# A change to a kernel

A Trainium2 kernel in Tile for eight cores. Each change is traced through the code before it is run; then its result is given, and at the end why.

## The inputs

From the reference program:

~~~python
kernel_name = 'mk_adaln_ffn_d2_seqx_r8_296993'
~~~

The reference program's inputs, by name, type and shape, before any split over the cores:

~~~text
x: bfloat16 [32, 32, 512]
cond_128: bfloat16 [32, 128]
fside_S_0: bfloat16 [32]
L0_cond_weight: bfloat16 [32, 8, 9]
L0_cond_c_weight: bfloat16 [32, 128]
L0_ffn_w_gate: bfloat16 [8, 170, 64]
L0_ffn_w_up: bfloat16 [8, 170, 64]
L0_ffn_w_down: bfloat16 [8, 64, 170]
L1_cond_W0: bfloat16 [128, 128]
L1_cond_b0: bfloat16 [128]
L1_cond_W1: bfloat16 [128, 128]
L1_cond_b1: bfloat16 [128]
L1_cond_W2: bfloat16 [128, 8]
L1_cond_b2: bfloat16 [8]
L1_cond_weight: bfloat16 [8, 32, 32, 1]
L1_cond_bias_k: bfloat16 [8, 32]
L1_ffn_gate_w: bfloat16 [32, 512]
L1_ffn_expert_w: bfloat16 [32, 512, 512]
L1_ffn_expert_b: bfloat16 [32, 512]
~~~

## The kernel

This version passes the check below.

~~~python
import numpy as np
import ml_dtypes
from concourse import bass, mybir
F32 = mybir.dt.float32
BF = mybir.dt.bfloat16
U32 = mybir.dt.uint32
AF = mybir.ActivationFunctionType
ALU = mybir.AluOpType
AX = mybir.AxisListType
ET = mybir.EngineType
GROUPS = [list(range(8))]
CAP = 32
NW = 8 * 170 * 64
def input_shard_spec():
    ax = ("core_a", "core_b", "hbm")
    pair = ("core_a", "core_b")
    return {
        "x": (ax, None, None),
        "cond_128": (ax, None),
        "L0_ffn_w_gate": (pair, "hbm", None),
        "L0_ffn_w_up": (pair, "hbm", None),
        "L0_ffn_w_down": (pair, None, "hbm"),
    }
def _signs():
    tr = [(1, 2, 3), (1, 4, 5), (1, 7, 6), (2, 4, 6), (2, 5, 7), (3, 4, 7), (3, 6, 5)]
    s = np.zeros((8, 8), np.float32)
    s[0, :] = 1.0
    for i in range(1, 8):
        s[i, i] = 1.0
        s[i, 0] = -1.0
    for a, b, c in tr:
        for p, q, r in ((a, b, c), (b, c, a), (c, a, b)):
            s[q, r] = 1.0
            s[p, r] = -1.0
    return s
S = _signs()
def _variants():
    out = []
    for a in range(4):
        pats, idx = [], []
        for k in range(8):
            p = (S[2 * a, k], S[2 * a + 1, k])
            if p not in pats:
                pats.append(p)
            idx.append(pats.index(p))
        out.append((pats, idx))
    return out
VAR = _variants()
_COLS = {}
def _pack(name, parts):
    at, cols = 0, []
    for n, v in parts.items():
        v = np.asarray(v, np.float32)
        _COLS[n] = (name, at, at + v.shape[1])
        at += v.shape[1]
        cols.append(v)
    return np.concatenate(cols, 1).astype(ml_dtypes.bfloat16)
def _consts():
    p = np.arange(128)
    sg = np.zeros((128, 16))
    for a in range(4):
        for v, (s0, s1) in enumerate(VAR[a][0]):
            sg[:64, a * 4 + v] = s0
            sg[64:, a * 4 + v] = s1
    second = {
        "sgn": sg,
        "pm": np.broadcast_to(np.array([-1.0, 1.0, -1.0, 1.0])[None, :], (128, 4)),
        "m32": p[:, None] // 32 == np.arange(4)[None, :],
        "dI": p[:, None] % 32 == np.arange(32)[None, :],
        "io0": np.broadcast_to(np.arange(0, 32)[None, :], (128, 32)),
        "io1": np.broadcast_to(np.arange(1, 33)[None, :], (128, 32)),
    }
    third = {"krep": np.arange(8)[:, None] == np.arange(256)[None, :] // 32}
    return _pack("c2", second), _pack("c3", third)
def _down_blocks(i, kap):
    j0 = i & 1
    want = [(j0, S[i, 2 * kap]), (1 - j0, S[i, 2 * kap + 1])]
    have = [(0, 1), (1, 1), (0, -1), (1, -1), (0, 1), (1, 1), (0, -1)]
    for f in range(7):
        for l in range(f + 1, 7):
            if have[f] == want[0] and have[l] == want[1]:
                return f, l + 1, l - f
    raise AssertionError
def kernel(tc, ins, outs):
    nc = tc.nc
    out = outs[0]
    V, A, G, T, SY = nc.vector, nc.scalar, nc.gpsimd, nc.tensor, nc.sync
    c2, c3 = _consts()
    t2 = nc.inline_tensor(c2, name="consts2")
    t3 = nc.inline_tensor(c3, name="consts3")
    with tc.sbuf_pool(name="sb", bufs=1) as sb, tc.psum_pool(name="ps", bufs=8) as ps:
        def pt(shape=(128, 512), dt=F32):
            return ps.tile(list(shape), dt, name="pt", tag="pt")
        def ptb():
            return pt((128, 1024), BF)
        def st(shape, dt=BF, name=None):
            return sb.tile(list(shape), dt, name=name)
        C2 = st([128, c2.shape[1]], name="C2")
        C3 = st([8, c3.shape[1]], name="C3")
        tiles = {"c2": C2, "c3": C3}
        K = {n: tiles[w][:, a:b] for n, (w, a, b) in _COLS.items()}
        wgu = st([85, 2, 3, 64], name="wgu")
        wd = st([128, 85], name="wd")
        xp = st([128, 520], name="xp")
        wcv = st([8, 32, 9], name="wcv")
        cd = st([4, 128], name="cd")
        ccw = st([32, 128], name="ccw")
        fs = st([1, 32], name="fs")
        W0 = st([128, 128], name="W0")
        W1 = st([128, 128], name="W1")
        W2 = st([128, 8], name="W2")
        b0 = st([1, 128], name="b0")
        b1 = st([1, 128], name="b1")
        b2 = st([1, 8], name="b2")
        wc = st([128, 2, 32], name="wc")
        bk = st([8, 32], name="bk")
        gw = st([32, 512], name="gw")
        eb = st([32, 512], name="eb")
        SY.dma_start(out=wgu[:, 0, 0:2, :], in_=ins["L0_ffn_w_gate"].rearrange("j o d -> o j d"))
        A.dma_start(out=wgu[:, 1, 0:2, :], in_=ins["L0_ffn_w_up"].rearrange("j o d -> o j d"))
        SY.dma_start(out=wd[:], in_=ins["L0_ffn_w_down"].rearrange("j d h -> (j d) h"))
        A.dma_start(out=wcv[:], in_=ins["L0_cond_weight"].rearrange("o c t -> c o t"))
        SY.dma_start(out=cd[:], in_=ins["cond_128"][:, :])
        A.dma_start(out=ccw[:], in_=ins["L0_cond_c_weight"][:, :])
        SY.dma_start(out=W0[:], in_=ins["L1_cond_W0"][:, :])
        SY.dma_start(out=b0[:], in_=ins["L1_cond_b0"][:].unsqueeze(0))
        SY.dma_start(out=xp[:, 4:516], in_=ins["x"].rearrange("n c l -> (n c) l"))
        SY.dma_start(out=W1[:], in_=ins["L1_cond_W1"][:, :])
        SY.dma_start(out=b1[:], in_=ins["L1_cond_b1"][:].unsqueeze(0))
        SY.dma_start(out=fs[:], in_=ins["fside_S_0"][:].unsqueeze(0))
        SY.dma_start(out=C2[:], in_=t2[:, :])
        SY.dma_start(out=W2[:], in_=ins["L1_cond_W2"][:, :])
        SY.dma_start(out=b2[:], in_=ins["L1_cond_b2"][:].unsqueeze(0))
        SY.dma_start(out=C3[:], in_=t3[:, :])
        SY.dma_start(out=bk[:], in_=ins["L1_cond_bias_k"][:, :])
        SY.dma_start(out=wc[:], in_=ins["L1_cond_weight"].rearrange("(h k) o i u -> (k o) h (i u)", h=2))
        SY.dma_start(out=gw[:], in_=ins["L1_ffn_gate_w"][:, :])
        SY.dma_start(out=eb[:], in_=ins["L1_ffn_expert_b"][:, :])
        ew = [st([128, 4, 512], name=f"ew{e}") for e in range(4)]
        pid = SY.partition_id()
        onest = st([128, 128], name="onest")
        G.memset(onest[:], 1.0)
        masks = {}
        def mask(name, rows, src, pattern, op, base, mult):
            if name not in masks:
                masks[name] = st([rows, 128], name=name)
            G.affine_select(
                out=masks[name][:], in_=src, pattern=pattern, compare_op=op, fill=0.0, base=base, channel_multiplier=mult
            )
            K[name] = masks[name][:]
        mask("ident", 128, onest[:], [[1, 128]], ALU.is_equal, 0, -1)
        mask("rep8", 8, onest[0:8, :], [[0, 16], [1, 8]], ALU.is_equal, 0, -1)
        mask("m8", 128, onest[:], [[-8, 16], [0, 8]], ALU.is_ge, 0, 1)
        mask("m8", 128, K["m8"], [[8, 16], [0, 8]], ALU.is_ge, 7, -1)
        mask("tri", 128, onest[:], [[1, 128]], ALU.is_ge, 0, -1)
        with tc.manual_schedule(engines={ET.PE, ET.Activation, ET.DVE}):
            _body(tc, nc, ins, out, locals())
def _body(tc, nc, ins, out, env):
    V, A, G, T, SY = nc.vector, nc.scalar, nc.gpsimd, nc.tensor, nc.sync
    sb, st, pt, ptb, K = env["sb"], env["st"], env["pt"], env["ptb"], env["K"]
    ident, iot0, iot1 = K["ident"], K["io0"], K["io1"]
    wgu, wd, xp, wcv = env["wgu"], env["wd"], env["xp"], env["wcv"]
    cd, ccw, fs, W0, W1, W2 = (env[n] for n in ("cd", "ccw", "fs", "W0", "W1", "W2"))
    b0, b1, b2, wc, bk, gw, eb, ew = (env[n] for n in ("b0", "b1", "b2", "wc", "bk", "gw", "eb", "ew"))
    warm = st([128, 512], name="warm")
    V.memset(warm[:], 0.0)
    halves = st([128, 128], F32, name="halves")
    V.memset(halves[:], 0.5 / NW)
    acc = st([128, 3], F32, name="acc")
    V.memset(acc[:], 0.0)
    ones = env["onest"][:]
    hT = st([128, 8, 2, 128], name="hT")
    D = st([128, 8, 448], name="D")
    V.memset(hT[64:128].rearrange("p k q f -> p (k q f)").bitcast(F32), 0.0)
    V.memset(D[64:128].rearrange("p r f -> p (r f)").bitcast(F32), 0.0)
    V.memset(xp[:, 0:4], 0.0)
    V.memset(xp[:, 516:520], 0.0)
    dum = st([128, 2], F32, name="dum")
    A.activation(dum[:, 0:1], halves[:, 0:1], AF.Gelu)
    def busy(n):
        p = pt()
        for _ in range(n):
            T.matmul(p[:], lhsT=warm[:, 0:128], rhs=warm[:], start=True, stop=True)
    busy(8)
    for m in range(2):
        V.tensor_reduce(
            acc[0:85, m : m + 1], wgu[:, m, 0:2, :].rearrange("p j d -> p (j d)"), axis=AX.X, op=ALU.add, apply_absolute_value=True
        )
    V.tensor_reduce(acc[:, 2:3], wd[:], axis=AX.X, op=ALU.add, apply_absolute_value=True)
    accs = st([128, 8, 3], F32, name="accs")
    with tc.collective(replica_groups=GROUPS, shared_outs=[accs[:]], sems=1) as cc:
        inc = cc.remote_dma_broadcast_einops(accs[:], acc[:], remote_sem=cc.sems[0], repeat="R p f -> S p R f")
        cc.wait_inc(cc.sems[0], inc, acquire=[accs[:]])
    A.copy(wgu[:, :, 2, :], wgu[:, :, 0, :])
    p = ptb()
    pv = p[:, 0 : 4 * 86].rearrange("p (g c) -> p g c", c=86)
    for m in range(2):
        for par in range(2):
            T.transpose(
                pv[:, par * 2 + m, 0:85], wgu[:, m, par : par + 2, :].rearrange("p j d -> p (j d)"), ident[0:85, 0:85]
            )
    ur = st([128, 4, 85], name="ur")
    A.copy(ur[:], pv[:, :, 0:85])
    p = ptb()
    T.transpose(p[0:85, 0:128], wd[:], ident)
    dr = st([85, 128], name="dr")
    A.copy(dr[:], p[0:85, 0:128])
    wt = st([128, 9, 128], name="wt")
    wv = wcv[:].rearrange("c o t -> c t o")
    def conv_w(t0, n):
        p = pt()
        T.matmul(
            p[:, 0 : n * 128],
            lhsT=K["rep8"][0:8, :],
            rhs=wv[:, t0 : t0 + n, :].unsqueeze(2).to_broadcast([8, n, 4, 32]),
            start=True,
            stop=True,
        )
        V.tensor_tensor(
            wt[:, t0 : t0 + n, :],
            p[:, 0 : n * 128].rearrange("p (t f) -> p t f", t=n),
            K["m8"].unsqueeze(1).to_broadcast([128, n, 128]),
            ALU.mult,
        )
    conv_w(0, 4)
    p = ptb()
    T.transpose(p[:, 0:4], cd[:], ident[0:4, 0:4])
    T.transpose(p[:, 4:36], ccw[:], ident[0:32, 0:32])
    cT = st([128, 36], name="cT")
    A.copy(cT[:], p[:, 0:36])
    cr = st([128, 4, 32], name="cr")
    G.tensor_tensor(
        cr[:],
        cT[:, 0:4].unsqueeze(2).to_broadcast([128, 4, 32]),
        cT[:, 4:36].unsqueeze(1).to_broadcast([128, 4, 32]),
        ALU.mult,
    )
    G.tensor_tensor(cr[0:1], cr[0:1], fs[:].unsqueeze(1).to_broadcast([1, 4, 32]), ALU.add)
    p = pt()
    T.matmul(p[:, 0:24], lhsT=halves[:], rhs=accs[:].rearrange("p r f -> p (r f)"), start=True, stop=True)
    s2 = st([128, 3], F32, name="s2")
    V.tensor_reduce(s2[:], p[:, 0:24].rearrange("p (r f) -> p f r", f=3), axis=AX.X, op=ALU.add)
    ns2 = st([128, 3], F32, name="ns2")
    V.tensor_scalar(ns2[:], s2[:], -1.0, None, ALU.mult)
    hi = st([128, 4, 85], name="hi")
    us = st([128, 4, 85], name="us")
    urm = ur[:].rearrange("p (r m) o -> p m r o", m=2)
    him = hi[:].rearrange("p (r m) o -> p m r o", m=2)
    usm = us[:].rearrange("p (r m) o -> p m r o", m=2)
    for m in range(2):
        V.tensor_scalar(him[:, m], urm[:, m], s2[:, m : m + 1], None, ALU.is_gt)
        V.scalar_tensor_tensor(usm[:, m], urm[:, m], ns2[:, m : m + 1], him[:, m], ALU.is_lt, ALU.subtract)
    p = pt()
    T.matmul(p[:, 0:4], lhsT=W0[:], rhs=cT[:, 0:4], start=True, stop=False)
    T.matmul(p[:, 0:4], lhsT=b0[:], rhs=ones[0:1, 0:4], start=False, stop=True)
    h1 = st([128, 4], name="h1")
    A.activation(h1[:], p[:, 0:4], AF.Gelu)
    conv_w(4, 4)
    conv_w(8, 1)
    hd = st([85, 128], name="hd")
    td = st([85, 128], name="td")
    ds = st([85, 512], name="ds")
    V.tensor_scalar(hd[:], dr[:], s2[0:85, 2:3], None, ALU.is_gt)
    V.scalar_tensor_tensor(td[:], dr[:], ns2[0:85, 2:3], hd[:], ALU.is_lt, ALU.subtract)
    G.tensor_tensor(
        ds[:].rearrange("p (v f) -> p v f", v=4),
        td[:].unsqueeze(1).to_broadcast([85, 4, 128]),
        K["pm"][0:85, :].unsqueeze(2).to_broadcast([85, 4, 128]),
        ALU.mult,
    )
    U = st([128, 8, 340], name="U")
    with tc.collective(replica_groups=GROUPS, shared_outs=[U[:], D[:]], sems=2) as cc:
        inc = cc.remote_dma_broadcast_einops(
            U[:], us[:].rearrange("p g o -> p (g o)"), remote_sem=cc.sems[0], repeat="R p f -> S p R f"
        )
        inc2 = cc.remote_dma_broadcast_einops(D[0:85], ds[:, 0:448], remote_sem=cc.sems[1], repeat="R p f -> S p R f")
        cc.wait_inc(cc.sems[0], inc, acquire=[U[:]])
        cc.wait_inc(cc.sems[1], inc2, acquire=[D[:]])
    SY, pid = nc.sync, env["pid"]
    for e in range(4):
        G.tensor_copy(ew[e][0:1, 0, 0:1], D[0:1, 0, 0:1])
        SY.dma_start(
            out=ew[e][:],
            in_=ins["L1_ffn_expert_w"][bass.ds(pid * 4 + e, 1), :, :].rearrange("e (c p) d -> p (e c) d", p=128),
        )
    xs = st([128, 4, 4, 128], name="xs")
    crf = cr[:].rearrange("p n c -> p (n c)")
    sgf = st([128, 16], F32, name="sgf")
    V.tensor_copy(sgf[:], K["sgn"])
    def conv(a, on_act):
        p = pt()
        for t in range(9):
            T.matmul(p[:, 0:128], lhsT=xp[:, a * 128 + t : a * 128 + t + 128], rhs=wt[:, t, :], start=(t == 0), stop=False)
        T.matmul(p[:, 0:128], lhsT=ones, rhs=crf, start=False, stop=True)
        nv = len(VAR[a][0])
        if on_act:
            for v in range(nv):
                A.activation(xs[:, a, v, :], p[:, 0:128], AF.Copy, scale=sgf[:, a * 4 + v : a * 4 + v + 1])
        else:
            V.tensor_tensor(
                xs[:, a, 0:nv, :],
                p[:, 0:128].unsqueeze(1).to_broadcast([128, nv, 128]),
                K["sgn"][:, a * 4 : a * 4 + nv].unsqueeze(2).to_broadcast([128, nv, 128]),
                ALU.mult,
            )
    p = pt()
    T.matmul(p[:, 0:4], lhsT=W1[:], rhs=h1[:], start=True, stop=False)
    T.matmul(p[:, 0:4], lhsT=b1[:], rhs=ones[0:1, 0:4], start=False, stop=True)
    h2 = st([128, 4], name="h2")
    A.activation(h2[:], p[:, 0:4], AF.Gelu)
    conv(0, False)
    p = pt()
    T.matmul(p[0:4, 0:8], lhsT=h2[:], rhs=W2[:], start=True, stop=False)
    T.matmul(p[0:4, 0:8], lhsT=ones[0:1, 0:4], rhs=b2[:], start=False, stop=True)
    sm = st([4, 8], F32, name="sm")
    sv = st([4, 4], F32, name="sv")
    V.tensor_reduce(sv[:, 0:1], p[0:4, 0:8], axis=AX.X, op=ALU.max, negate=True)
    A.activation(sm[:], p[0:4, 0:8], AF.Exp, bias=sv[:, 0:1], accum_out=sv[:, 1:2])
    A.activation(dum[:, 1:2], halves[:, 0:1], AF.Silu)
    conv(1, False)
    V.reciprocal(sv[:, 2:3], sv[:, 1:2])
    att = st([4, 8], name="att")
    V.tensor_scalar(att[:], sm[:], sv[:, 2:3], None, ALU.mult)
    conv(2, False)
    conv(3, True)
    nsg = st([128, 1], F32, name="nsg")
    fin = st([128, 1], F32, name="fin")
    V.tensor_scalar(nsg[:], s2[:, 0:1], -2.0, None, ALU.mult)
    V.scalar_tensor_tensor(fin[:], s2[:, 1:2], -4.0, s2[:, 2:3], ALU.mult, ALU.mult)
    h = st([128, 8, 2, 85], name="h")
    U5 = U[:].rearrange("p (b h) (q f) -> p b h q f", h=2, q=2)
    def gate_up(k):
        p = pt()
        for a in range(4):
            m = (2 * a) ^ k
            T.matmul(
                p[:, 0:340],
                lhsT=xs[:, a, VAR[a][1][k], :],
                rhs=U5[:, m // 2, :, m % 2, :],
                start=(a == 0),
                stop=(a == 3),
            )
        p4 = p[:, 0:340].rearrange("p (h m o) -> p h m o", h=2, m=2)
        sl = sb.tile([128, 2, 85], F32, name="sl", tag="sl", bufs=3)
        A.activation(sl[:], p4[:, :, 0, :], AF.Silu, scale=nsg[:, 0:1])
        V.tensor_tensor(h[:, k], p4[:, :, 1, :], sl[:], ALU.mult)
    def h_t(k):
        p = ptb()
        for q in range(2):
            T.transpose(p[0:85, q * 128 : (q + 1) * 128], h[:, k, q, :], ident)
        dst = hT[0:85, k, :, :].rearrange("p q f -> p (q f)")
        if k % 2 == 0:
            A.copy(dst, p[0:85, 0:256])
        else:
            V.tensor_copy(dst, p[0:85, 0:256])
    gate_up(0)
    p = ptb()
    T.transpose(p[0:8, 0:4], att[:], ident[0:4, 0:4])
    attT = st([8, 4], name="attT")
    V.tensor_copy(attT[:], p[0:8, 0:4])
    gate_up(1)
    R = st([8, 4, 32], name="R")
    V.tensor_tensor(
        R[:],
        attT[:].unsqueeze(2).to_broadcast([8, 4, 32]),
        bk[:].unsqueeze(1).to_broadcast([8, 4, 32]),
        ALU.mult,
    )
    Rm = R[:].rearrange("p n o -> p (n o)")
    p = pt()
    for hf in range(2):
        T.matmul(p[:, hf * 4 : hf * 4 + 4], lhsT=K["krep"][:, hf * 128 : hf * 128 + 128], rhs=attT[:], start=True, stop=True)
    E = st([128, 8, 32], name="E")
    V.tensor_tensor(
        E[:],
        p[:, 0:8].unsqueeze(2).to_broadcast([128, 8, 32]),
        K["dI"].unsqueeze(1).to_broadcast([128, 8, 32]),
        ALU.mult,
    )
    gate_up(2)
    h_t(0)
    gate_up(3)
    h_t(1)
    p = pt()
    for hf in range(2):
        T.matmul(
            p[:, 0:32],
            lhsT=E[:, hf * 4 : hf * 4 + 4, :].rearrange("p n o -> p (n o)"),
            rhs=wc[:, hf, :],
            start=(hf == 0),
            stop=(hf == 1),
        )
    BT = st([128, 4, 32], name="BT")
    V.tensor_tensor(
        BT[:],
        p[:, 0:32].unsqueeze(1).to_broadcast([128, 4, 32]),
        K["m32"].unsqueeze(2).to_broadcast([128, 4, 32]),
        ALU.mult,
    )
    gate_up(4)
    h_t(2)
    gT = st([128, 4, 32], name="gT")
    p = ptb()
    for c in range(4):
        T.transpose(p[:, c * 32 : c * 32 + 32], gw[:, c * 128 : (c + 1) * 128], ident[0:32, 0:32])
    T.transpose(p[:, 128:256], BT[:].rearrange("p n i -> p (n i)"), ident)
    B = st([128, 128], name="B")
    V.tensor_copy(gT[:].rearrange("p c e -> p (c e)"), p[:, 0:128])
    V.tensor_copy(B[:], p[:, 128:256])
    Bm = B[:]
    gate_up(5)
    h_t(3)
    p = pt()
    T.matmul(p[:, 0:1], lhsT=Rm, rhs=ones[0:8, 0:1], start=True, stop=True)
    ab = st([128, 1], F32, name="ab")
    V.tensor_copy(ab[:], p[:, 0:1])
    gate_up(6)
    h_t(4)
    gate_up(7)
    h_t(5)
    D4 = D[:].rearrange("p (b h) (v f) -> p b h v f", h=2, v=7)
    accd = [pt() for _ in range(4)]
    def down(kap, i):
        f, l, stp = _down_blocks(i, kap)
        for q in range(2):
            T.matmul(
                accd[kap][:, 0:128],
                lhsT=hT[:, i, q, :],
                rhs=D4[:, (i >> 1) ^ kap, q, f:l:stp, :],
                start=(i == 0 and q == 0),
                stop=(i == 7 and q == 1),
            )
    for i in range(4):
        down(0, i)
    h_t(6)
    for i in range(4):
        down(1, i)
    for i in range(4, 6):
        down(0, i)
    h_t(7)
    for i in range(4, 6):
        down(1, i)
    down(0, 6)
    down(1, 6)
    down(0, 7)
    down(1, 7)
    x1 = st([128, 512], F32, name="x1")
    y1 = st([128, 512], F32, name="y1")
    x1b = st([128, 512], name="x1b")
    x2T = st([128, 4, 128], name="x2T")
    x2 = st([128, 512], name="x2")
    pm = pt()
    p2 = pt()
    T.matmul(pm[:], lhsT=ones[0:8, :], rhs=Rm.unsqueeze(1).to_broadcast([8, 4, 128]), start=True, stop=True)
    def resid(c):
        cs = slice(c * 128, c * 128 + 128)
        V.scalar_tensor_tensor(x1b[:, cs], accd[c][:, 0:128], fin[:, 0:1], xp[:, 4 + c * 128 : 132 + c * 128], ALU.mult, ALU.add)
    def mix(c):
        cs = slice(c * 128, c * 128 + 128)
        T.matmul(pm[:, cs], lhsT=x1b[:, cs], rhs=Bm, start=False, stop=True, skip_group_check=True)
        A.copy(x2T[:, c], pm[:, cs])
    def rest(c):
        cs = slice(c * 128, c * 128 + 128)
        A.activation(y1[:, cs], accd[c][:, 0:128], AF.Copy, scale=fin[:, 0:1])
        G.tensor_tensor(x1[:, cs], y1[:, cs], xp[:, 4 + c * 128 : 132 + c * 128], ALU.add)
    resid(0)
    resid(1)
    for i in range(8):
        down(2, i)
    mix(0)
    mix(1)
    rest(0)
    rest(1)
    resid(2)
    for i in range(8):
        down(3, i)
    mix(2)
    resid(3)
    rest(2)
    T.matmul(p2[:, 0:384], lhsT=Bm, rhs=x1b[:, 0:384], start=True, stop=True)
    mix(3)
    pl = pt()
    for c in range(4):
        T.matmul(pl[:, 0:32], lhsT=x2T[:, c, :], rhs=gT[:, c, :], start=(c == 0), stop=(c == 3))
    T.matmul(p2[:, 384:512], lhsT=Bm, rhs=x1b[:, 384:512], start=True, stop=True, skip_group_check=True)
    A.activation(x2[:], p2[:], AF.Identity, bias=ab[:, 0:1])
    rest(3)
    WT = [st([128, 4, 512], name=f"WT{e}") for e in range(4)]
    def expert_t(e, c2, eng):
        p = ptb()
        for c in range(2):
            for oc in range(4):
                T.transpose(
                    p[:, c * 512 + oc * 128 : c * 512 + oc * 128 + 128],
                    ew[e][:, oc, (c2 * 2 + c) * 128 : (c2 * 2 + c + 1) * 128],
                    ident,
                )
        dst = WT[e][:, c2 * 2 : c2 * 2 + 2, :].rearrange("p c f -> p (c f)")
        if eng is V:
            V.tensor_copy(dst, p[:])
        else:
            A.copy(dst, p[:])
    expert_t(0, 0, A)
    mx = st([128, 8], F32, name="mx")
    mi = st([128, 8], U32, name="mi")
    V.max(mx[:], pl[:, 0:32])
    V.max_index(mi[:], mx[:], pl[:, 0:32])
    oe = st([128, 2, 32], name="oe")
    V.tensor_tensor(
        oe[:],
        iot0.unsqueeze(1).to_broadcast([128, 2, 32]),
        mi[:, 0:2].unsqueeze(2).to_broadcast([128, 2, 32]),
        ALU.is_equal,
    )
    pp = pt()
    T.matmul(pp[:, 0:32], lhsT=K["tri"], rhs=oe[:, 0, :], start=True, stop=False)
    T.matmul(pp[:, 0:32], lhsT=K["tri"], rhs=oe[:, 1, :], start=False, stop=True)
    msk = st([128, 32], name="msk")
    V.tensor_tensor(msk[:], oe[:, 0, :], oe[:, 1, :], ALU.add)
    pos = st([128, 32], name="pos")
    V.tensor_tensor(pos[:], pp[:, 0:32], msk[:], ALU.mult)
    P = st([128, 2, 8, 2, CAP], name="P")
    posv = pos[:].rearrange("p (s h e) -> p h s e", h=2, e=2)
    def slots(eng, hf):
        eng.tensor_tensor(
            P[:, hf],
            iot1.unsqueeze(1).unsqueeze(1).to_broadcast([128, 8, 2, CAP]),
            posv[:, hf].unsqueeze(3).to_broadcast([128, 8, 2, CAP]),
            ALU.is_equal,
        )
    slots(V, 0)
    slots(V, 1)
    expert_t(0, 1, A)
    XS = [st([128, 8, 4, 64], name=f"XS{i}") for i in range(2)]
    XG = [st([128, 8, 256], name=f"XG{i}") for i in range(2)]
    def gather(hf, c, eng):
        p = pt()
        T.matmul(
            p[:],
            lhsT=x2[:, c * 128 : (c + 1) * 128],
            rhs=P[:, hf].rearrange("p s e q -> p (s e q)"),
            start=True,
            stop=True,
        )
        src = p[:].rearrange("p (s f) -> p s f", s=8)
        if eng is V:
            V.tensor_copy(XS[hf][:, :, c, :], src)
        else:
            A.copy(XS[hf][:, :, c, :], src)
    gather(0, 0, A)
    gather(0, 1, A)
    gather(0, 2, V)
    gather(0, 3, A)
    gather(1, 0, V)
    gather(1, 1, A)
    gather(1, 2, V)
    gather(1, 3, A)
    with tc.collective(replica_groups=GROUPS, shared_outs=[XG[0][:], XG[1][:]], sems=2) as cc:
        incs = [
            cc.remote_dma_broadcast_einops(
                XG[i][:], XS[i][:].rearrange("p s c f -> p s (c f)"), remote_sem=cc.sems[i], rearrange="R P S F -> S P R F"
            )
            for i in range(2)
        ]
        for i in range(2):
            cc.wait_inc(cc.sems[i], incs[i], acquire=[XG[i][:]])
    p = pt()
    T.matmul(p[:, 0:32], lhsT=ones, rhs=msk[:], start=True, stop=True)
    key = st([128, 32], F32, name="key")
    V.scalar_tensor_tensor(key[:], p[:, 0:32], 32.0, iot0, ALU.mult, ALU.add)
    kmx = st([128, 8], F32, name="kmx")
    kix = st([128, 8], U32, name="kix")
    kov = st([128, 8], U32, name="kov")
    V.max(kmx[:], key[:])
    V.max_index(kix[:], kmx[:], key[:])
    V.tensor_scalar(kov[:], kmx[:], float((CAP + 1) * 32), None, ALU.is_ge)
    df = st([128, 4], F32, name="df")
    cwt = st([128, 32], name="cwt")
    tw = st([128, 32], name="tw")
    V.tensor_tensor(df[:, 0:1], mx[:, 0:1], mx[:, 1:2], ALU.subtract)
    A.activation(df[:, 1:2], df[:, 0:1], AF.Tanh, scale=0.5)
    expert_t(1, 0, A)
    expert_t(1, 1, V)
    V.tensor_scalar(df[:, 2:3], df[:, 1:2], 0.5, 0.5, ALU.mult, ALU.add)
    V.tensor_scalar(df[:, 3:4], df[:, 1:2], -0.5, 0.5, ALU.mult, ALU.add)
    V.tensor_scalar(tw[:], oe[:, 0, :], df[:, 2:3], None, ALU.mult)
    V.scalar_tensor_tensor(cwt[:], oe[:, 1, :], df[:, 3:4], tw[:], ALU.mult, ALU.add)
    Pw = st([128, 8, 2, 2, CAP], name="Pw")
    cwv = cwt[:].rearrange("p (s h e) -> p h s e", h=2, e=2)
    for hf in range(2):
        G.tensor_tensor(Pw[:, :, hf], P[:, hf], cwv[:, hf].unsqueeze(3).to_broadcast([128, 8, 2, CAP]), ALU.mult)
    XR = st([128, 2, 4, 4, 8, 16], name="XR")
    def relay(hf, c):
        V.tensor_copy(XR[:, hf, c], XG[hf][:, :, c * 64 : c * 64 + 64].rearrange("p r (g s) -> p g r s", s=16))
    def ffn(pf, hf, g, c, c0, n):
        T.matmul(
            pf[:, 0:n],
            lhsT=XR[:, hf, c, g].rearrange("p r s -> p (r s)"),
            rhs=WT[hf * 2 + g // 2][:, c, c0 : c0 + n],
            start=(c == 0),
            stop=(c == 3),
        )
    YA = st([128, 4, 512], name="YA")
    YB = [st([128, 4, 256], name=f"YB{i}") for i in range(2)]
    Z = st([128, 8, 512], name="Z")
    PT = st([128, 8, 128], name="PT")
    cwT = st([32, 128], name="cwT")
    pa = [pt() for _ in range(4)]
    for c in range(4):
        relay(0, c)
        for g in range(4):
            ffn(pa[g], 0, g, c, 0, 512)
    for g in range(4):
        if g % 2 == 0:
            A.copy(YA[:, g, :], pa[g][:])
        else:
            V.tensor_copy(YA[:, g, :], pa[g][:])
    expert_t(2, 0, A)
    expert_t(2, 1, V)
    expert_t(3, 0, A)
    expert_t(3, 1, V)
    for c in range(4):
        relay(1, c)
    for i in range(2):
        for g in range(4):
            p = pt()
            for c in range(4):
                ffn(p, 1, g, c, i * 256, 256)
            if g % 2 == 0:
                A.copy(YB[i][:, g, :], p[:, 0:256])
            else:
                V.tensor_copy(YB[i][:, g, :], p[:, 0:256])
    ret = "R (S s) g f -> S (g s) R f"
    zs = [Z[0:64], Z[64:128, :, 0:256], Z[64:128, :, 256:512]]
    with tc.collective(replica_groups=GROUPS, shared_outs=[Z[:]], sems=3) as cc:
        incs = [
            cc.remote_dma_broadcast_einops(z, y[:], remote_sem=cc.sems[i], rearrange=ret)
            for i, (z, y) in enumerate(zip(zs, (YA, YB[0], YB[1])))
        ]
        for i, z in enumerate(zs):
            cc.wait_inc(cc.sems[i], incs[i], acquire=[z])
    own = {ET.PE, ET.Activation, ET.DVE, ET.SP}
    flag = nc.values_load(kov[0:1, 0:1], engines=own, min_val=0, max_val=1)
    with tc.If(flag > 0):
        _overflow(tc, nc, ins, env, x1, x2T, cwt, pos, kix, kov, kmx)
    p = ptb()
    for c in range(8):
        T.transpose(p[:, c * 128 : (c + 1) * 128], Pw[:, c].rearrange("p h e q -> p (h e q)"), ident)
    A.copy(PT[:, 0:4].rearrange("p c f -> p (c f)"), p[:, 0:512])
    V.tensor_copy(PT[:, 4:8].rearrange("p c f -> p (c f)"), p[:, 512:1024])
    p = ptb()
    T.transpose(p[0:32, 0:128], cwt[:], ident)
    V.tensor_copy(cwT[:], p[0:32, 0:128])
    pc = [pt() for _ in range(2)]
    res = [st([128, 256], name=f"res{i}") for i in range(2)]
    every = [st([128, 8, 256], name=f"every{i}") for i in range(2)]
    for i in range(2):
        hs = slice(i * 256, i * 256 + 256)
        T.matmul(pc[i][:, 0:256], lhsT=cwT[:], rhs=eb[:, hs], start=True, stop=False)
    for i in range(2):
        hs = slice(i * 256, i * 256 + 256)
        for c in range(8):
            T.matmul(pc[i][:, 0:256], lhsT=PT[:, c, :], rhs=Z[:, c, hs], start=False, stop=(c == 7))
        V.tensor_tensor(res[i][:], pc[i][:, 0:256], x1[:, hs], ALU.add)
    with tc.collective(replica_groups=GROUPS, shared_outs=[every[0][:], every[1][:]], sems=2) as cc:
        incs = [
            cc.remote_dma_broadcast_einops(every[i][:], res[i][:], remote_sem=cc.sems[i], repeat="R p f -> S p R f")
            for i in range(2)
        ]
        for i in range(2):
            cc.wait_inc(cc.sems[i], incs[i], acquire=[every[i][:]])
    ov = out.rearrange("(r n) c l -> (n c) r l", r=8)
    for i in range(2):
        SY.dma_start(out=ov[:, :, i * 256 : i * 256 + 256], in_=every[i][:])
def _overflow(tc, nc, ins, env, x1, x2T, cwt, pos, kix, kov, kmx):
    V, A, T, SY = nc.vector, nc.scalar, nc.tensor, nc.sync
    sb, st, pt, ptb, K = env["sb"], env["st"], env["pt"], env["ptb"], env["K"]
    left = st([128, 32], F32, name="left")
    V.scalar_tensor_tensor(left[:], pos[:], float(CAP) + 0.5, cwt[:], ALU.is_gt, ALU.mult)
    kif = st([128, 8], F32, name="kif")
    V.tensor_copy(kif[:], kix[:])
    sel = st([128, 32], F32, name="sel")
    wj = st([128, 1], F32, name="wj")
    we = st([128, 4, 512], name="we")
    weT = st([128, 4, 512], name="weT")
    for j in range(256 // (CAP + 1)):
        e = nc.values_load(kix[0:1, j : j + 1], engines={ET.SP}, min_val=0, max_val=31)
        SY.dma_start(
            out=we[:], in_=ins["L1_ffn_expert_w"][bass.ds(e, 1), :, :].rearrange("e (c p) d -> p (e c) d", p=128)
        )
        V.tensor_scalar(sel[:], K["io0"], kif[:, j : j + 1], None, ALU.is_equal)
        V.tensor_tensor(sel[:], sel[:], left[:], ALU.mult)
        V.tensor_reduce(wj[:], sel[:], axis=AX.X, op=ALU.add)
        for c2 in range(2):
            p = ptb()
            for c in range(2):
                for oc in range(4):
                    o = c * 512 + oc * 128
                    T.transpose(p[:, o : o + 128], we[:, oc, (c2 * 2 + c) * 128 : (c2 * 2 + c + 1) * 128], K["ident"])
            A.copy(weT[:, c2 * 2 : c2 * 2 + 2, :].rearrange("p c f -> p (c f)"), p[:])
        p = pt()
        for c in range(4):
            T.matmul(p[:], lhsT=x2T[:, c, :], rhs=weT[:, c, :], start=(c == 0), stop=(c == 3))
        V.scalar_tensor_tensor(x1[:], p[:], wj[:, 0:1], x1[:], ALU.mult, ALU.add)
~~~

## The check

Each version is built for the chip and then run in the instruction-level simulator with its race detector on. The run must end, and the outputs must be finite and agree with the reference within bounds. A version can fail by a data race, a semaphore race, a deadlock, NaN or inf, wrong values, a read of memory that it has not written, or a refusal by the build. The simulator fills memory that was never written with NaN and refuses most reads of bytes that still belong to an earlier tile. Tile gives a tile its slot at its first write; tiles of one tag take their slots in the order in which the code first writes them, while other ready work may be reordered; a deadlock over slots is found when the kernel is built.

## Change 1, to the kernel above

~~~diff
--- before.py
+++ after.py
@@ -4,6 +4,7 @@
 F32 = mybir.dt.float32
 BF = mybir.dt.bfloat16
 U32 = mybir.dt.uint32
+I32 = mybir.dt.int32
 AF = mybir.ActivationFunctionType
 ALU = mybir.AluOpType
 AX = mybir.AxisListType
@@ -88,6 +89,7 @@
     c2, c3 = _consts()
     t2 = nc.inline_tensor(c2, name="consts2")
     t3 = nc.inline_tensor(c3, name="consts3")
+    tz = nc.inline_tensor(np.zeros((43, 3584), ml_dtypes.bfloat16), name="zeros")
     with tc.sbuf_pool(name="sb", bufs=1) as sb, tc.psum_pool(name="ps", bufs=8) as ps:
         def pt(shape=(128, 512), dt=F32):
             return ps.tile(list(shape), dt, name="pt", tag="pt")
@@ -121,7 +123,7 @@
         SY.dma_start(out=wd[:], in_=ins["L0_ffn_w_down"].rearrange("j d h -> (j d) h"))
         A.dma_start(out=wcv[:], in_=ins["L0_cond_weight"].rearrange("o c t -> c o t"))
         SY.dma_start(out=cd[:], in_=ins["cond_128"][:, :])
-        A.dma_start(out=ccw[:], in_=ins["L0_cond_c_weight"][:, :])
+        SY.dma_start(out=ccw[:], in_=ins["L0_cond_c_weight"][:, :])
         SY.dma_start(out=W0[:], in_=ins["L1_cond_W0"][:, :])
         SY.dma_start(out=b0[:], in_=ins["L1_cond_b0"][:].unsqueeze(0))
         SY.dma_start(out=xp[:, 4:516], in_=ins["x"].rearrange("n c l -> (n c) l"))
@@ -136,6 +138,8 @@
         SY.dma_start(out=wc[:], in_=ins["L1_cond_weight"].rearrange("(h k) o i u -> (k o) h (i u)", h=2))
         SY.dma_start(out=gw[:], in_=ins["L1_ffn_gate_w"][:, :])
         SY.dma_start(out=eb[:], in_=ins["L1_ffn_expert_b"][:, :])
+        D = st([128, 8, 448], name="D")
+        SY.dma_start(out=D[85:128].rearrange("p r f -> p (r f)"), in_=tz[:, :])
         ew = [st([128, 4, 512], name=f"ew{e}") for e in range(4)]
         pid = SY.partition_id()
         onest = st([128, 128], name="onest")
@@ -169,10 +173,8 @@
     acc = st([128, 3], F32, name="acc")
     V.memset(acc[:], 0.0)
     ones = env["onest"][:]
-    hT = st([128, 8, 2, 128], name="hT")
-    D = st([128, 8, 448], name="D")
+    hT, D = st([128, 8, 2, 128], name="hT"), env["D"]
     V.memset(hT[64:128].rearrange("p k q f -> p (k q f)").bitcast(F32), 0.0)
-    V.memset(D[64:128].rearrange("p r f -> p (r f)").bitcast(F32), 0.0)
     V.memset(xp[:, 0:4], 0.0)
     V.memset(xp[:, 516:520], 0.0)
     dum = st([128, 2], F32, name="dum")
@@ -191,6 +193,25 @@
     with tc.collective(replica_groups=GROUPS, shared_outs=[accs[:]], sems=1) as cc:
         inc = cc.remote_dma_broadcast_einops(accs[:], acc[:], remote_sem=cc.sems[0], repeat="R p f -> S p R f")
         cc.wait_inc(cc.sems[0], inc, acquire=[accs[:]])
+    wt = st([128, 9, 128], name="wt")
+    wv = wcv[:].rearrange("c o t -> c t o")
+    def conv_w(t0, n, on_dve):
+        p = pt()
+        T.matmul(
+            p[:, 0 : n * 128],
+            lhsT=K["rep8"][0:8, :],
+            rhs=wv[:, t0 : t0 + n, :].unsqueeze(2).to_broadcast([8, n, 4, 32]),
+            start=True,
+            stop=True,
+        )
+        src = p[:, 0 : n * 128].rearrange("p (t f) -> p t f", t=n)
+        m8 = K["m8"].unsqueeze(1).to_broadcast([128, n, 128])
+        if on_dve:
+            V.tensor_tensor(wt[:, t0 : t0 + n, :], src, m8, ALU.mult)
+        else:
+            A.copy(wt[:, t0 : t0 + n, :], src)
+            G.tensor_tensor(wt[:, t0 : t0 + n, :], wt[:, t0 : t0 + n, :], m8, ALU.mult)
+    conv_w(0, 4, True)
     A.copy(wgu[:, :, 2, :], wgu[:, :, 0, :])
     p = ptb()
     pv = p[:, 0 : 4 * 86].rearrange("p (g c) -> p g c", c=86)
@@ -205,24 +226,7 @@
     T.transpose(p[0:85, 0:128], wd[:], ident)
     dr = st([85, 128], name="dr")
     A.copy(dr[:], p[0:85, 0:128])
-    wt = st([128, 9, 128], name="wt")
-    wv = wcv[:].rearrange("c o t -> c t o")
-    def conv_w(t0, n):
-        p = pt()
-        T.matmul(
-            p[:, 0 : n * 128],
-            lhsT=K["rep8"][0:8, :],
-            rhs=wv[:, t0 : t0 + n, :].unsqueeze(2).to_broadcast([8, n, 4, 32]),
-            start=True,
-            stop=True,
-        )
-        V.tensor_tensor(
-            wt[:, t0 : t0 + n, :],
-            p[:, 0 : n * 128].rearrange("p (t f) -> p t f", t=n),
-            K["m8"].unsqueeze(1).to_broadcast([128, n, 128]),
-            ALU.mult,
-        )
-    conv_w(0, 4)
+    conv_w(4, 4, False)
     p = ptb()
     T.transpose(p[:, 0:4], cd[:], ident[0:4, 0:4])
     T.transpose(p[:, 4:36], ccw[:], ident[0:32, 0:32])
@@ -255,8 +259,7 @@
     T.matmul(p[:, 0:4], lhsT=b0[:], rhs=ones[0:1, 0:4], start=False, stop=True)
     h1 = st([128, 4], name="h1")
     A.activation(h1[:], p[:, 0:4], AF.Gelu)
-    conv_w(4, 4)
-    conv_w(8, 1)
+    conv_w(8, 1, True)
     hd = st([85, 128], name="hd")
     td = st([85, 128], name="td")
     ds = st([85, 512], name="ds")
@@ -285,30 +288,25 @@
         )
     xs = st([128, 4, 4, 128], name="xs")
     crf = cr[:].rearrange("p n c -> p (n c)")
-    sgf = st([128, 16], F32, name="sgf")
-    V.tensor_copy(sgf[:], K["sgn"])
-    def conv(a, on_act):
+    def conv(a):
         p = pt()
         for t in range(9):
             T.matmul(p[:, 0:128], lhsT=xp[:, a * 128 + t : a * 128 + t + 128], rhs=wt[:, t, :], start=(t == 0), stop=False)
         T.matmul(p[:, 0:128], lhsT=ones, rhs=crf, start=False, stop=True)
         nv = len(VAR[a][0])
-        if on_act:
-            for v in range(nv):
-                A.activation(xs[:, a, v, :], p[:, 0:128], AF.Copy, scale=sgf[:, a * 4 + v : a * 4 + v + 1])
-        else:
-            V.tensor_tensor(
-                xs[:, a, 0:nv, :],
-                p[:, 0:128].unsqueeze(1).to_broadcast([128, nv, 128]),
-                K["sgn"][:, a * 4 : a * 4 + nv].unsqueeze(2).to_broadcast([128, nv, 128]),
-                ALU.mult,
-            )
+        V.tensor_tensor(
+            xs[:, a, 0:nv, :],
+            p[:, 0:128].unsqueeze(1).to_broadcast([128, nv, 128]),
+            K["sgn"][:, a * 4 : a * 4 + nv].unsqueeze(2).to_broadcast([128, nv, 128]),
+            ALU.mult,
+        )
     p = pt()
     T.matmul(p[:, 0:4], lhsT=W1[:], rhs=h1[:], start=True, stop=False)
     T.matmul(p[:, 0:4], lhsT=b1[:], rhs=ones[0:1, 0:4], start=False, stop=True)
     h2 = st([128, 4], name="h2")
     A.activation(h2[:], p[:, 0:4], AF.Gelu)
-    conv(0, False)
+    busy(4)
+    conv(0)
     p = pt()
     T.matmul(p[0:4, 0:8], lhsT=h2[:], rhs=W2[:], start=True, stop=False)
     T.matmul(p[0:4, 0:8], lhsT=ones[0:1, 0:4], rhs=b2[:], start=False, stop=True)
@@ -317,12 +315,12 @@
     V.tensor_reduce(sv[:, 0:1], p[0:4, 0:8], axis=AX.X, op=ALU.max, negate=True)
     A.activation(sm[:], p[0:4, 0:8], AF.Exp, bias=sv[:, 0:1], accum_out=sv[:, 1:2])
     A.activation(dum[:, 1:2], halves[:, 0:1], AF.Silu)
-    conv(1, False)
+    conv(1)
     V.reciprocal(sv[:, 2:3], sv[:, 1:2])
     att = st([4, 8], name="att")
     V.tensor_scalar(att[:], sm[:], sv[:, 2:3], None, ALU.mult)
-    conv(2, False)
-    conv(3, True)
+    conv(2)
+    conv(3)
     nsg = st([128, 1], F32, name="nsg")
     fin = st([128, 1], F32, name="fin")
     V.tensor_scalar(nsg[:], s2[:, 0:1], -2.0, None, ALU.mult)
@@ -449,16 +447,21 @@
     x1b = st([128, 512], name="x1b")
     x2T = st([128, 4, 128], name="x2T")
     x2 = st([128, 512], name="x2")
-    pm = pt()
+    pms = [pt() for _ in range(3)]
     p2 = pt()
-    T.matmul(pm[:], lhsT=ones[0:8, :], rhs=Rm.unsqueeze(1).to_broadcast([8, 4, 128]), start=True, stop=True)
+    for b, n in enumerate((256, 128, 128)):
+        T.matmul(pms[b][:, 0:n], lhsT=ones[0:8, :], rhs=Rm.unsqueeze(1).to_broadcast([8, n // 128, 128]), start=True, stop=True)
     def resid(c):
         cs = slice(c * 128, c * 128 + 128)
         V.scalar_tensor_tensor(x1b[:, cs], accd[c][:, 0:128], fin[:, 0:1], xp[:, 4 + c * 128 : 132 + c * 128], ALU.mult, ALU.add)
     def mix(c):
         cs = slice(c * 128, c * 128 + 128)
-        T.matmul(pm[:, cs], lhsT=x1b[:, cs], rhs=Bm, start=False, stop=True, skip_group_check=True)
-        A.copy(x2T[:, c], pm[:, cs])
+        b, o = (0, c * 128) if c < 2 else (c - 1, 0)
+        T.matmul(pms[b][:, o : o + 128], lhsT=x1b[:, cs], rhs=Bm, start=False, stop=True, skip_group_check=True)
+        if c == 1:
+            A.copy(x2T[:, 0:2].rearrange("p c f -> p (c f)"), pms[0][:, 0:256])
+        elif c > 1:
+            A.copy(x2T[:, c], pms[b][:, 0:128])
     def rest(c):
         cs = slice(c * 128, c * 128 + 128)
         A.activation(y1[:, cs], accd[c][:, 0:128], AF.Copy, scale=fin[:, 0:1])
@@ -486,7 +489,7 @@
     A.activation(x2[:], p2[:], AF.Identity, bias=ab[:, 0:1])
     rest(3)
     WT = [st([128, 4, 512], name=f"WT{e}") for e in range(4)]
-    def expert_t(e, c2, eng):
+    def expert_t(e, c2):
         p = ptb()
         for c in range(2):
             for oc in range(4):
@@ -495,12 +498,15 @@
                     ew[e][:, oc, (c2 * 2 + c) * 128 : (c2 * 2 + c + 1) * 128],
                     ident,
                 )
+        return e, c2, p
+    def expert_c(held, eng):
+        e, c2, p = held
         dst = WT[e][:, c2 * 2 : c2 * 2 + 2, :].rearrange("p c f -> p (c f)")
         if eng is V:
             V.tensor_copy(dst, p[:])
         else:
             A.copy(dst, p[:])
-    expert_t(0, 0, A)
+    expert_c(expert_t(0, 0), A)
     mx = st([128, 8], F32, name="mx")
     mi = st([128, 8], U32, name="mi")
     V.max(mx[:], pl[:, 0:32])
@@ -528,9 +534,10 @@
             posv[:, hf].unsqueeze(3).to_broadcast([128, 8, 2, CAP]),
             ALU.is_equal,
         )
+    kmx = st([128, 8], F32, name="kmx")
     slots(V, 0)
+    V.max(kmx[:], pp[:, 0:32])
     slots(V, 1)
-    expert_t(0, 1, A)
     XS = [st([128, 8, 4, 64], name=f"XS{i}") for i in range(2)]
     XG = [st([128, 8, 256], name=f"XG{i}") for i in range(2)]
     def gather(hf, c, eng):
@@ -564,31 +571,15 @@
         ]
         for i in range(2):
             cc.wait_inc(cc.sems[i], incs[i], acquire=[XG[i][:]])
-    p = pt()
-    T.matmul(p[:, 0:32], lhsT=ones, rhs=msk[:], start=True, stop=True)
-    key = st([128, 32], F32, name="key")
-    V.scalar_tensor_tensor(key[:], p[:, 0:32], 32.0, iot0, ALU.mult, ALU.add)
-    kmx = st([128, 8], F32, name="kmx")
-    kix = st([128, 8], U32, name="kix")
-    kov = st([128, 8], U32, name="kov")
-    V.max(kmx[:], key[:])
-    V.max_index(kix[:], kmx[:], key[:])
-    V.tensor_scalar(kov[:], kmx[:], float((CAP + 1) * 32), None, ALU.is_ge)
-    df = st([128, 4], F32, name="df")
-    cwt = st([128, 32], name="cwt")
-    tw = st([128, 32], name="tw")
-    V.tensor_tensor(df[:, 0:1], mx[:, 0:1], mx[:, 1:2], ALU.subtract)
-    A.activation(df[:, 1:2], df[:, 0:1], AF.Tanh, scale=0.5)
-    expert_t(1, 0, A)
-    expert_t(1, 1, V)
-    V.tensor_scalar(df[:, 2:3], df[:, 1:2], 0.5, 0.5, ALU.mult, ALU.add)
-    V.tensor_scalar(df[:, 3:4], df[:, 1:2], -0.5, 0.5, ALU.mult, ALU.add)
-    V.tensor_scalar(tw[:], oe[:, 0, :], df[:, 2:3], None, ALU.mult)
-    V.scalar_tensor_tensor(cwt[:], oe[:, 1, :], df[:, 3:4], tw[:], ALU.mult, ALU.add)
-    Pw = st([128, 8, 2, 2, CAP], name="Pw")
-    cwv = cwt[:].rearrange("p (s h e) -> p h s e", h=2, e=2)
-    for hf in range(2):
-        G.tensor_tensor(Pw[:, :, hf], P[:, hf], cwv[:, hf].unsqueeze(3).to_broadcast([128, 8, 2, CAP]), ALU.mult)
+    over = int(np.float32(CAP + 1).view(np.int32))
+    flag = nc.values_load(kmx[127:128, 0:1].bitcast(I32), engines={ET.PE, ET.Activation, ET.DVE, ET.SP})
+    with tc.If(flag >= over):
+        _overflow(tc, nc, ins, env, x1, x2T, oe, mx, msk, pos)
+    held = [expert_t(0, 1), expert_t(1, 0), expert_t(1, 1)]
+    expert_c(held[0], V)
+    expert_c(held[1], A)
+    expert_c(held[2], V)
+    held = [expert_t(2, 0), expert_t(2, 1), expert_t(3, 0)]
     XR = st([128, 2, 4, 4, 8, 16], name="XR")
     def relay(hf, c):
         V.tensor_copy(XR[:, hf, c], XG[hf][:, :, c * 64 : c * 64 + 64].rearrange("p r (g s) -> p g r s", s=16))
@@ -610,15 +601,21 @@
         relay(0, c)
         for g in range(4):
             ffn(pa[g], 0, g, c, 0, 512)
+    cwt = _weights(nc, st, oe, mx, "")
+    Pw = st([128, 8, 2, 2, CAP], name="Pw")
+    cwv = cwt[:].rearrange("p (s h e) -> p h s e", h=2, e=2)
+    for hf in range(2):
+        G.tensor_tensor(Pw[:, :, hf], P[:, hf], cwv[:, hf].unsqueeze(3).to_broadcast([128, 8, 2, CAP]), ALU.mult)
+    held.append(expert_t(3, 1))
+    expert_c(held[0], A)
+    expert_c(held[1], V)
+    expert_c(held[2], A)
     for g in range(4):
-        if g % 2 == 0:
+        if g % 2 == 1:
             A.copy(YA[:, g, :], pa[g][:])
         else:
             V.tensor_copy(YA[:, g, :], pa[g][:])
-    expert_t(2, 0, A)
-    expert_t(2, 1, V)
-    expert_t(3, 0, A)
-    expert_t(3, 1, V)
+    expert_c(held[3], V)
     for c in range(4):
         relay(1, c)
     for i in range(2):
@@ -639,10 +636,6 @@
         ]
         for i, z in enumerate(zs):
             cc.wait_inc(cc.sems[i], incs[i], acquire=[z])
-    own = {ET.PE, ET.Activation, ET.DVE, ET.SP}
-    flag = nc.values_load(kov[0:1, 0:1], engines=own, min_val=0, max_val=1)
-    with tc.If(flag > 0):
-        _overflow(tc, nc, ins, env, x1, x2T, cwt, pos, kix, kov, kmx)
     p = ptb()
     for c in range(8):
         T.transpose(p[:, c * 128 : (c + 1) * 128], Pw[:, c].rearrange("p h e q -> p (h e q)"), ident)
@@ -652,6 +645,7 @@
     T.transpose(p[0:32, 0:128], cwt[:], ident)
     V.tensor_copy(cwT[:], p[0:32, 0:128])
     pc = [pt() for _ in range(2)]
+    busy(6)
     res = [st([128, 256], name=f"res{i}") for i in range(2)]
     every = [st([128, 8, 256], name=f"every{i}") for i in range(2)]
     for i in range(2):
@@ -672,9 +666,30 @@
     ov = out.rearrange("(r n) c l -> (n c) r l", r=8)
     for i in range(2):
         SY.dma_start(out=ov[:, :, i * 256 : i * 256 + 256], in_=every[i][:])
-def _overflow(tc, nc, ins, env, x1, x2T, cwt, pos, kix, kov, kmx):
+def _weights(nc, st, oe, mx, name):
+    V, A = nc.vector, nc.scalar
+    df = st([128, 4], F32, name="df" + name)
+    cwt = st([128, 32], name="cwt" + name)
+    tw = st([128, 32], name="tw" + name)
+    V.tensor_tensor(df[:, 0:1], mx[:, 0:1], mx[:, 1:2], ALU.subtract)
+    A.activation(df[:, 1:2], df[:, 0:1], AF.Tanh, scale=0.5)
+    V.tensor_scalar(df[:, 2:3], df[:, 1:2], 0.5, 0.5, ALU.mult, ALU.add)
+    V.tensor_scalar(df[:, 3:4], df[:, 1:2], -0.5, 0.5, ALU.mult, ALU.add)
+    V.tensor_scalar(tw[:], oe[:, 0, :], df[:, 2:3], None, ALU.mult)
+    V.scalar_tensor_tensor(cwt[:], oe[:, 1, :], df[:, 3:4], tw[:], ALU.mult, ALU.add)
+    return cwt
+def _overflow(tc, nc, ins, env, x1, x2T, oe, mx, msk, pos):
     V, A, T, SY = nc.vector, nc.scalar, nc.tensor, nc.sync
     sb, st, pt, ptb, K = env["sb"], env["st"], env["pt"], env["ptb"], env["K"]
+    p = pt()
+    T.matmul(p[:, 0:32], lhsT=env["onest"][:], rhs=msk[:], start=True, stop=True)
+    key = st([128, 32], F32, name="key")
+    V.scalar_tensor_tensor(key[:], p[:, 0:32], 32.0, K["io0"], ALU.mult, ALU.add)
+    kmx = st([128, 8], F32, name="kmxo")
+    kix = st([128, 8], U32, name="kix")
+    V.max(kmx[:], key[:])
+    V.max_index(kix[:], kmx[:], key[:])
+    cwt = _weights(nc, st, oe, mx, "o")
     left = st([128, 32], F32, name="left")
     V.scalar_tensor_tensor(left[:], pos[:], float(CAP) + 0.5, cwt[:], ALU.is_gt, ALU.mult)
     kif = st([128, 8], F32, name="kif")
~~~

### Trace

1. The diff in order.
   - `I32` is added, along with a DRAM constant `tz` of 43×3584 bf16.
   - The `ccw` load moves to the SP queue.
   - `D` is allocated in `kernel`; a DMA zeroes `D[85:128]` and the DVE memset of `D[64:128]` goes.
   - `conv_w` moves up and gains `on_dve`; taps 4–7 go through ScalarE, then an in-place GpSimd multiply.
   - `conv` loses its ScalarE branch and `sgf`; `busy(4)` is added.
   - `pm` becomes `pms`, three banks; `mix(1)` copies two chunks.
   - `expert_t` splits into `expert_t`/`expert_c`; up to four `held` tiles of tag `pt` stay open.
   - `kmx` now comes from `pp`; the flag and the `If` move ahead of the expert matmuls; `key`, `kix` and a second weights copy move inside the `If`.
   - `_weights` is a new function; YA copy engines swap; `busy(6)` is added.

2. Are all rows of `D` written before `down` reads 128 partitions? The new DMA covers `D[85:128]`, 43 rows of 8·448 = 3584, equal to `tz`. The broadcast writes `D[0:85]` from `ds[:, 0:448]` for 8 senders. 85 + 43 = 128, and the two writers no longer overlap. `acquire=[D[:]]` with `shared_outs=[U[:], D[:]]` names the whole tile, and the DMA is a recorded writer of it. 43 is prime, so by the Trainium skill's DMA page the transfer may use one engine; that is slow but legal, at a handful of descriptors. `env["D"]` exists because `locals()` is taken after `D` is bound.

3. Does `hT` still have zeros opposite those rows? `V.memset(hT[64:128]...)` stays and `h_t` fills 0:85, so 85–127 contribute 0·0.

4. `conv_w(4, 4, False)`: `A.copy(wt[:, 4:8, :], src)` reads PSUM, and `G.tensor_tensor` has only `wt` and `m8`, both SBUF. The skill's PSUM page bars GpSimd from PSUM, and no operand of this multiply is there. Is rounding new? `rep8` is a one-hot, so PSUM holds exact bf16 values and the 0/1 mask is exact; values agree. `conv` reads `wt` after the in-place write as a tracked dependency. Tap 8 and taps 0–3 stay on DVE. `wcv`, `rep8` and `m8` are all written before the moved call.

5. `conv(3)` on DVE: `xs[:, 3, 0:nv, :]` is fully written from `K["sgn"]`, the same signs as `sgf` held. No other line reads `sgf`.

6. `pms`: the widths 256, 128, 128 give `n // 128` = 2, 1, 1, matching the rhs `[8, n//128, 128]`. In bank 0 one `start=True` writes 256 columns, so bits are set there. `mix(0)` adds at 0:128, `mix(1)` at 128:256, both `start=False`. `mix(2)` has b=1, o=0; `mix(3)` has b=2, o=0. The bias is the same per 128 columns, so the sums equal the old ones. `mix(0)` copies nothing; `mix(1)` copies `pms[0][:, 0:256]` into `x2T[:, 0:2]`. All four chunks are filled before `pl`.

7. Do slots suffice there? Order of first writes: accd0, accd1 (with `h_t(6)`, `h_t(7)` short-lived), pms0–2, accd2, accd3, p2, pl. Through p2 there are eight long tiles at most. `pl` is a ninth, but accd0 and accd1 end at `rest(0)` and `rest(1)`, and pms0 ends at the copy in `mix(1)`, all earlier on ScalarE and independent of `pl`. If slots rotate strictly, accd3 would wait on accd0, released by `rest(0)`, which precedes `down(3, i)`. No cycle.

8. The flag. `tri` keeps entries where column ≥ partition, so `pp` row 127 is the total over 128 tokens for each expert. `V.max(kmx[:], pp[:, 0:32])` puts the largest total at `kmx[127, 0]`. The threshold is the bit pattern of 33.0, 0x42040000. Positive fp32 patterns order like integers, and a count never exceeds 128 (0x43000000), below 2^31. Thus `flag >= over` holds exactly when some count is at least 33, as the old `(CAP + 1) * 32` test did. The bitcast keeps 4 bytes. Is the missing `min_val`/`max_val` a trouble? The flag indexes no memory; the load's default bounds are not printed, and nothing printed rejects it.

9. The body of the `If`. It reads `x1` (all four `rest` calls are earlier), `x2T`, `oe`, `mx`, `msk`, `pos`, `env["onest"]`, each written before. Its engines are PE, ScalarE, DVE and SP, all in the load's list; `_weights` uses only DVE and ScalarE. Names `kmxo`, `dfo`, `cwto`, `two` do not clash with the outer ones. `kix` is written before the SP load of it. Outside, `cwt` is always made by `_weights(..., "")`, so skipping the block leaves nothing unwritten. Later `res` adds `pc` to `x1`, so early accumulation is equivalent. No `pt` tile is open across the block: `pp` was last read by `V.max` and `pos`, and gather tiles are copied out.

10. Could the earlier `If` block a peer? XG's sends and waits are emitted before it, and the block holds no collective. A core that takes it only arrives later at Z.

11. Held tiles: the first three (0,1), (1,0), (1,1), then (2,0), (2,1), (3,0) make 6. `pa[0]`, `pa[1]` make 8; `pa[2]` and `pa[3]` need two of the first three, drained by `expert_c` on DVE, ScalarE, DVE, all placed before `relay(0, 0)`. Then open: 3 + 4 = 7, and (3,1) is the eighth. The next `pt` comes after four `expert_c` and four YA copies, none of which waits on a later PE write. Exactly 8 of 8, without a cycle.

12. Do the experts have weights? `WT[0]` chunks 0–1 come from the early `expert_c`, 2–3 from held (0,1); `WT[1]` from the next two. `ffn(p, 1, g, ...)` uses `WT[2]` and `WT[3]`, filled by the four later copies. The `held` list is rebound only after its first three are consumed. YA takes g = 0, 2 on DVE and 1, 3 on ScalarE, so all four are covered.

13. `busy(4)` and `busy(6)` write a fresh `pt` from `warm`, memset at the start. At `busy(6)` the two `pc` tiles are named but unwritten, so they hold no slot yet.

14. Weighing: no fault followed from any step. The riskiest access is the slot count around `expert_t(3, 1)`; the three `expert_c` calls ahead of the `relay(0, c)` loop close it. The residual doubt is the integer-view flag load, whose builder bounds are unprinted. The forecast is that the version passes.

Verdict before the run: it passes the check (chance of passing: 84 in 100).

### Result

The version passed the check.

## Why change 1 passed

A near version deadlocked:

~~~text
concourse.bass_interp.DeadlockException: Deadlock detected!
Tile pt_667 (needed by I-666, BassTileConditionalBlock from kernel.py::577) is waiting for a slot of tag 'pt' (without tag= or offset=, a tile's tag is its name) of pool 'ps' (bufs=8); only 3 of that tag's slots are held (by pt_633, pt_642, pt_651), but this control-flow block can't start until as many are free as its body uses.
If the tiles on a line above must be live at the same time, raise bufs= for their tag or give some of them another tag.
Core 0, ins I-972, InstTensorCopy from kernel.py::506 deadlocked waiting for instruction I-666, BassTileConditionalBlock from kernel.py::577 to start in instruction I-972
[cut]
~~~

From that version to this one:

~~~diff
--- before.py
+++ after.py
@@ -572,9 +572,9 @@
         for i in range(2):
             cc.wait_inc(cc.sems[i], incs[i], acquire=[XG[i][:]])
-    held = [expert_t(0, 1), expert_t(1, 0), expert_t(1, 1)]
     over = int(np.float32(CAP + 1).view(np.int32))
     flag = nc.values_load(kmx[127:128, 0:1].bitcast(I32), engines={ET.PE, ET.Activation, ET.DVE, ET.SP})
     with tc.If(flag >= over):
         _overflow(tc, nc, ins, env, x1, x2T, oe, mx, msk, pos)
+    held = [expert_t(0, 1), expert_t(1, 0), expert_t(1, 1)]
     expert_c(held[0], V)
     expert_c(held[1], A)
~~~

The place most easily broken is the slot demand of `with tc.If(flag >= over)` on tag `pt`, which has `bufs=8`. The near version's message gives the rule: a control-flow block "can't start until as many are free as its body uses". `_overflow` writes one `pt` tile for `msk`, then two `ptb()` and one `pt()` in each of `256 // (CAP + 1)` = 7 trips, 22 in all. How the builder counts reuse is not printed; evidently five free slots were too few.

In the near version `held = [expert_t(0, 1), expert_t(1, 0), expert_t(1, 1)]` stood before the block. Those are likely the three held tiles, pt_633, pt_642 and pt_651. They are freed only by the `expert_c` copies, which come after the block. The message shows the copy I-972 waiting for I-666, the block, while I-666 waits for slots: a cycle. Tile found it while building, so no program existed.

In the passing version the `held` line comes after the `If`. Before the block every `pt` tile has its last reader already issued: `expert_c(expert_t(0, 0), A)` transposes and copies together, each `gather` copies out its own tile, and `pp` is read by `V.max(kmx[:], pp[:, 0:32])` and `pos`. All eight slots can therefore come free before the block without anything behind it.

On a chip. No chip run of this version is shown, and a pass in the simulator leaves that open.

The trace in hindsight. The forecast was right. Step 9 decided it: "No `pt` tile is open across the block" is exactly the condition that the near version broke. The step did not state the block's slot demand or count its 22 tiles, and step 14 ranked another slot count as the riskiest place. Step 10 is false in one detail: `cc.wait_inc` by default executes nothing, so XG's waits are only declared before the block, and they fall on the reads of `XG` in `relay`, which come after it; its conclusion stands because the sends precede the block. The pass settles step 8's open doubt: the flag load without `min_val` and `max_val` builds and runs. Whether the simulated inputs took the `If` arm is not shown.

To carry over. When a conditional block is moved among tiles held open across several calls, check that as many slots of a tag as the tiles first written in its body need (at most `bufs`; here all eight of `pt`) can come free before the block, because the block waits for all the slots its body needs at once.
